# A change to a kernel

A Trainium2 kernel in raw Bass. Each change is traced through the code before it is run; then its result is given, and at the end why.

## The inputs

From the reference program:

~~~python
kernel_name = 'mk_recurrent_d1_jaxref_r4_5720d6'
~~~

The reference program's inputs, by name, type and shape:

~~~text
L0_attn_x: float32 [2, 2048, 256]
L0_attn_Ws: float32 [16, 256]
L0_attn_bs: float32 [16]
L0_attn_Wi: float32 [16, 256]
L0_attn_bi: float32 [16]
L0_attn_Wo: float32 [256, 16]
L0_attn_bo: float32 [256]
L0_attn_Wg: float32 [256, 256]
L0_attn_bg: float32 [256]
L0_attn_ln_w: float32 [256]
L0_attn_ln_b: float32 [256]
L0_attn_A: float32 [16, 16]
L0_ffn_input_ids: int32 [2, 128]
L0_ffn_gate_w: float32 [16, 256]
L0_ffn_gate_b: float32 [16]
L0_ffn_w13: float32 [16, 256, 256]
L0_ffn_w2: float32 [16, 256, 128]
L0_ffn_w13_s: float32 [256, 256]
L0_ffn_w2_s: float32 [256, 128]
~~~

## The kernel

This version passes the check below. Parts that the changes do not touch are left out, as marked.

~~~python
import concourse.bass as bass
from concourse import mybir
from contextlib import ExitStack
import numpy as np
PHASE_TILES = (12, 8, 12)
GROUP_TILES = (4, 4, 4, 8, 4, 4, 4)
EXPERTS, CHOICES, TILES = 16, 4, 32
FULL_FIRST = PHASE_TILES[0] * CHOICES - EXPERTS + 1
FULL_SECOND = (PHASE_TILES[0] + PHASE_TILES[1]) * CHOICES - 2 * EXPERTS + 1
MAIN_PAGES = TILES * CHOICES
PAGES = MAIN_PAGES + EXPERTS
def recurrent_gated_moe(nc: bass.Bass, x, w13t, w2t, router_wt, router_b, gate_wt, gate_b_row, state_wt, input_wt,
# ... lines 13 to 17 left out
    P = 128
    T, D = x.shape
    KD = D // P
    NT = T // P
    E = router_wt.shape[2]
    N = rec_at.shape[0]
    F = w2t.shape[0]
# ... lines 25 to 43 left out
    PAIRS = [*range(E, E + OPEN_AT, 2), *range(0, E, 2), *range(E + OPEN_AT, PAGES, 2)]
    NPAIR = len(PAIRS)
# ... lines 46 to 65 left out
    SLOTS = 3
    ORDER_E = (E, *range(E))
    RS = 2 * E
    NHALF = NT // 2
    HK = 3 * N + 3
# ... lines 71 to 76 left out
    X_RING, XN_RING = 4, 6
    XB_RING, YS_RING, AHEAD = 6, 5, 5
    H_BEHIND, DOWN_BEHIND = 1, 3
    PASSES_OF_PAIRS = NPAIR + DOWN_BEHIND
    UP_BANKS, INNER_RING = 4, 4
    XB_SHIFT = 2
    FT = 2
    NU = NT // FT
# ... lines 85 to 97 left out
    with ctx:
        def sb(name, shape, dt=f32):
            return ctx.enter_context(nc.sbuf_tensor(name, shape, dt))
        def sem(name):
            return ctx.enter_context(nc.semaphore(name))
# ... lines 103 to 112 left out
        H_rows = x_flat[:, 0:T // 2].bitcast(f16)
# ... lines 114 to 124 left out
        h_parts = xn_flat[:, 0:PW].bitcast(f16).rearrange("p (s b i f) -> p s b i f", s=INNER_RING, b=2, i=2)
# ... lines 126 to 133 left out
        x_blk = st_flat[:, 0:XB_RING * PW // 2].bitcast(f16).rearrange("p (r i k t) -> p r i k t", r=XB_RING, i=2, k=KD)
# ... lines 135 to 174 left out
        outw_f, outw_c, outw_rows = sb("outw_f", [P, D]), sb("outw_c", [P, D], f16), sb("outw_rows", [P, D], f16)
# ... lines 176 to 208 left out
        bank = [ctx.enter_context(nc.psum_tensor(f"bank{i}", [P, 512], f32)) for i in range(8)]
        TP, ROUTE, SG, SU, GATE = [bank[0], bank[1]], [bank[2], bank[6]], bank[4], bank[5], bank[7]
        GATES = [GATE, bank[3]]
# ... lines 212 to 215 left out
        GU, YP, SP = [bank[2], bank[3], bank[0], bank[4]], [bank[5], bank[1]], [bank[6], bank[7]]
# ... lines 217 to 250 left out
        xb_in = [sem(f"x_block_in{i}") for i in range(XB_RING)]
# ... lines 252 to 265 left out
                                                             sem("experts_step"))
        w_lo, sh_hidden, sh_lo, gate_pre = sem("w_lo"), sem("sh_hidden"), sem("sh_lo"), sem("gate_pre")
        gate_w_step, gate_b_step, state_step, state_b_step = (sem("gate_w_step"), sem("gate_b_step"), sem("state_step"),
                                                              sem("state_b_step"))
        out_b_step, outw_step, weights_step = sem("out_b_step"), sem("outw_step"), sem("weights_step")
        scan_added = sem("scan_added")
        u_scaled, scan_carry, flag_step, h_lo_state = (sem("u_scaled"), sem("scan_carry"), sem("flag_step"),
                                                       sem("h_lo_state"))
        q_low_done = sem("q_low_done")
        pair_hidden, pair_lo, pair_hT = sem("pair_hidden"), sem("pair_lo"), sem("pair_hT")
        mix_gated, mix_done, combined, product, summed = (sem("mix_gated"), sem("mix_done"), sem("combined"),
                                                          sem("product"), sem("summed"))
        x_normed, x_hi, xT_hi, scored = sem("x_normed"), sem("x_hi"), sem("xT_hi"), sem("scored")
        w_hi, sh_silu_done, sh_hi, gate_done = sem("w_hi"), sem("sh_silu_done"), sem("sh_hi"), sem("gate_done")
        u_made, tanh_done, h_hi_state = sem("u_made"), sem("tanh_done"), sem("h_hi_state")
        pair_silu, pair_hi, pair_y = sem("pair_silu"), sem("pair_hi"), sem("pair_y")
        q_done, silu_done = sem("q_done"), sem("silu_done")
        x_t, logits, ranked, counted, experts_mm = (sem("x_t"), sem("logits"), sem("ranked"), sem("counted"),
# ... lines 284 to 291 stand in the diff
            eng.wait_ge(s, 1)
            eng.sem_inc(s, -1)
        def differs(eng):
            eng.wait_ge(flag_step, 3)
            return eng.value_load(flag[0:1, 0:1], min_val=0, max_val=P * C)
        U_SLOT = 4
        SILU, PRODUCT, ADD, STORE = 6, 7, 8, 11
        SCAN0 = [6, 24]
        SHIFT = {21: 0, 48: 1}
        OUT_SLOT = 43
        CHECK, FALLBACK, PARTS = 50, 54, 55
        UNIT_PAIR = tuple(40 + 10 * c // 3 for c in range(10))
        STATES_SLOT = 86
        RANK_SLOT = {6: 4, 21: 5, 36: 6}
        EXPERT_SLOT = {17: 1, 46: 2}
        CHOOSE_SLOT = {5: 13, 6: 28}
        PAGE_SLOT = {4: 8, 5: 23, 6: 38}
        PASSED_SLOT = {1: 15, 2: 44}
        UNIT_SLOT = {SLOTS * p: c for c, p in enumerate(UNIT_PAIR)}
# ... lines 311 to 316 stand in the diff
                if 0 <= at_ < STEPS[p] // 2 * 3 and at_ % 3 < 2:
                    return p, at_ // 3 * 2 + at_ % 3
            return None
        def unit_place(slot, offset):
            return UNIT_SLOT.get(slot - offset)
        def in_tail(c, offset):
            return c >= len(UNIT_PAIR) or SLOTS * UNIT_PAIR[c] + offset >= SLOTS * PASSES_OF_PAIRS
        def tile_order(c):
            if c < NU - 1:
                return [(k, j) for k in range(TOPK) for j in range(FT)]
            return [(k, j) for j in range(FT) for k in range(TOPK)]
        def xb_at(n):
            return (n + XB_SHIFT) % XB_RING
        def under(n):
# ... lines 331 to 336 stand in the diff
        @block.sync
        def _(eng):
            def load_x(b):
                if b >= X_RING:
                    eng.wait_ge(x_normed, b - X_RING + 1)
                eng.dma_start(x_ring[:, b % X_RING, :, :], x_view[:, b * BT:(b + 1) * BT, :]).then_inc(x_in[b % X_RING], 16)
            def load_weights(n):
                e_idx, i = ORDER_E[n], n % STAGES
                if n >= STAGES:
                    eng.wait_ge(w_lo, n - STAGES + 1)
                eng.dma_start(w_stage[:, i, 0:WG], w13t[:, e_idx, :]).then_inc(w_in[i], 16)
                eng.dma_start(w_stage[:, i, WG:WH], w2t[:, e_idx, :]).then_inc(w_in[i], 16)
            def fill(s, first, end):
                rows = x_slots[first * P:end * P, :].rearrange("(p b) w -> p b w", p=P)
                eng.dma_start(rows, zero_h[:, None, :].to_broadcast([P, end - first, 2 * D])).then_inc(filled[s], 16)
            EARLY = (2, 5)
            def fill_piece(i):
                fill(1 if i < FILLED_AHEAD[1] else 2, *FILL_PIECES[i])
# ... lines 355 to 360 left out
            for g in range(G):
                eng.dma_start(rec_bd[g * N:(g + 1) * N, g * N:(g + 1) * N], rec_at).then_inc(rec_in, 16)
            for n in range(1, STAGES):
                load_weights(n)
            for b in range(X_RING, NB):
                load_x(b)
                if b == X_RING + 1:
                    for i in range(EARLY[0]):
                        fill_piece(i)
            for i in range(EARLY[0], EARLY[1]):
                fill_piece(i)
            for n in range(STAGES, E + 1):
                load_weights(n)
                if STAGES < n <= STAGES + len(FILL_PIECES) - EARLY[1]:
                    fill_piece(EARLY[1] + n - STAGES - 1)
            def load_blocks(n):
                b = PAIRS[n]
# ... lines 378 to 384 stand in the diff
                if n == PHASE_PAIR[2]:
                    eng.wait_ge(filled[0], 16)
                    eng.wait_ge(filled[1], 16 * FILLED_AHEAD[1])
                    eng.wait_ge(filled[2], 16 * (FILLED_AHEAD[2] - FILLED_AHEAD[1]))
                eng.dma_start_transpose(x_blk[:, xb_at(n), :, :, :].rearrange("p i k t -> p (i k) t"),
                                        x_slots[b * P:(b + 2) * P, :]).then_inc(xb_in[n % XB_RING], 16)
            def store_y(n):
                b = PAIRS[n]
                eng.wait_ge(pair_y, n + 1)
                eng.dma_start(ys_view[:, b:b + 2, :], y_ring[:, n % YS_RING, :, :]).then_inc(y_out[n % YS_RING], 16)
            def load_x_again(c):
                r = c % XF_RING
                if c >= XF_RING:
                    eng.wait_ge(summed, c - XF_RING + 1)
                eng.dma_start(x_fin[:, r, :, :], x_view[:, c * FT:(c + 1) * FT, :]).then_inc(xf_in[r], 16)
            def load_x_quiet(c):
                r = c % XM_RING
# ... lines 402 to 410 left out
            def place_states():
                eng.wait_ge(h_stored, 16)
                eng.wait_ge(h_ones, 1)
                for row, i in enumerate((0, 1, 0)):
                    eng.dma_start(H_rows[row * N:(row + 1) * N, :].rearrange("n (g c) -> n g c", g=G),
# ... lines 416 to 419 left out
            def beside(slot):
                if slot == PARTS + 1:
                    store_states()
                if slot == STATES_SLOT:
                    place_states()
                if (c := mix_place(slot, -8)) is not None:
                    load_x_quiet(c)
                if (c := unit_place(slot, -6)) is not None:
                    load_x_again(c)
                if (c := unit_place(slot, STORE)) is not None:
                    store_out(c)
            for n in range(AHEAD):
                load_blocks(n)
            for n in range(PASSES_OF_PAIRS):
                if n >= DOWN_BEHIND + 1:
                    store_y(n - DOWN_BEHIND - 1)
                if n + AHEAD < NPAIR:
                    load_blocks(n + AHEAD)
                beside(SLOTS * n)
                beside(SLOTS * n + 1)
                beside(SLOTS * n + 2)
            store_y(NPAIR - 1)
            for c in range(len(UNIT_PAIR), NU):
# ... lines 443 to 451 left out
        def _(eng):
# ... lines 453 to 488 left out
            def half_pair(h):
# ... lines 490 to 492 left out
                elif m >= DOWN_BEHIND + 4:
                    eng.wait_ge(pair_y, m - DOWN_BEHIND - 3)
# ... lines 495 to 501 left out
            def beside_gather(i):
                h = GATHER_HALF + int(i / PER_HALF_GATHER)
                if h <= 2 * NPAIR:
# ... lines 505 to 540 left out
            eng.memset(H_rows[2 * N:4 * N, :], XS).then_inc(h_ones, 1)
# ... lines 542 to 544 left out
        def _(eng):
# ... lines 546 to 562 left out
            def route_batch(b):
# ... lines 564 to 568 left out
                for i in range(BT):
                    n = b * BT + i
                    at_ = n % NHALF * RS
                    for j, (pa, pw, k) in enumerate(order):
                        mm = eng.matmul(ROUTE[n // NHALF][:, at_:at_ + RS], xT[b][:, pa, k, i * P:(i + 1) * P],
                                        rs_p[:, pw, k, :], start=j == 0, stop=j == len(order) - 1)
                mm.then_inc(logits, 1)
            def rank(g):
# ... lines 577 to 592 left out
                for i in range(nt - 1):
                    mm = eng.matmul(cols[:, (i + 1) * E:].rearrange("p (t e) -> p t e", e=E), ones_h[:, :],
                                    chosen_any[:, t0 + i:t0 + i + 1, :].to_broadcast([P, nt - 1 - i, E]),
                                    start=False, stop=i == nt - 2)
                mm.then_inc(ranked, 1)
            def count(i):
                first, last = ((0, TILE0[1] - 1) if i == 0 else
                               (GRP0[SECOND_GROUP + i - 1], GRP0[SECOND_GROUP + i - 1] + GROUP_TILES[SECOND_GROUP + i - 1] - 1))
                for n in range(first, last + 1):
                    mm = eng.matmul(count_cols(i), ones_h[:, :], chosen_any[:, n, :], start=n == first, stop=n == last)
                mm.then_inc(counted, 1)
# ... lines 604 to 614 left out
            def bias_products():
                eng.wait_ge(state_step, 2)
                eng.wait_ge(lnb_in, 16)
                for k in range(KD):
                    mm = eng.matmul(GATE[:, D:D + 1], state_rep[:, k, :, :].rearrange("p g n -> p (g n)"),
                                    lnb_sb[:, k:k + 1], start=k == 0, stop=k == KD - 1)
                mm.then_inc(state_b_mm, 1)
                eng.wait_ge(gate_b_step, 1)
                eng.wait_ge(gate_in, 16)
                for k in range(KD):
                    mm = eng.matmul(GATE[:, 0:D], lnb_rep[:, k, :], gate_f[:, k, :], start=k == 0, stop=k == KD - 1)
                mm.then_inc(gate_b_mm, 1)
            def gates(b, half):
# ... lines 628 to 637 left out
                for i2 in range(2):
                    i = half * 2 + i2
                    steps = [(k, pz, pw) for k in range(KD) for pz, pw in SPLIT3]
                    for j, (k, pz, pw) in enumerate(steps):
                        mm = eng.matmul(GATES[half][:, i2 * D:(i2 + 1) * D], xT[b][:, pz, k, i * P:(i + 1) * P],
                                        gate_p[:, pw, k, :], start=j == 0, stop=j == len(steps) - 1)
                mm.then_inc(gate_mm, 1)
            def shared_up(b):
# ... lines 646 to 650 left out
                for half, bk, signal in ((0, SG, sh_up_g), (1, SU, sh_up_u)):
                    steps = [(k, px, pw) for k in range(KD) for px, pw in SPLIT3]
                    for j, (k, px, pw) in enumerate(steps):
                        at_w = pw * WH + (2 * k + half) * F
                        mm = eng.matmul(bk[:, :], w_shared[:, at_w:at_w + F], xT[b][:, px, k, :], start=j == 0,
                                        stop=j == len(steps) - 1)
                    mm.then_inc(signal, 1)
# ... lines 658 to 700 left out
            def pair_up(n):
                gu = GU[n % UP_BANKS]
                eng.wait_ge(xb_in[n % XB_RING], 16 * (n // XB_RING + 1))
                if n >= UP_BANKS:
                    eng.wait_ge(pair_hT, n - UP_BANKS + 1)
                elif n == 0:
                    eng.wait_ge(scored, NB)
                    eng.wait_ge(u_scaled, 1)
                elif n == 1:
                    eng.wait_ge(gate_pre, 2 * NB)
                elif n == 2:
                    eng.wait_ge(xT_hi, NB)
                else:
                    eng.wait_ge(sh_silu_done, NB)
                for j in range(2):
                    b = PAIRS[n] + j
                    if b >= E and b % VL == 0:
                        load_experts(b)
                    steps = [(k, px, pw) for k in range(KD) for px, pw in SPLIT3]
                    for i, (k, px, pw) in enumerate(steps):
                        mm = eng.matmul(
# ... lines 722 to 734 stand in the diff
                if n >= 2:
                    eng.wait_ge(pair_y, n - 1)
                elif n == 1:
                    eng.wait_ge(xT_lo, NB)
                for j in range(2):
                    for i, (ph, pw) in enumerate(SPLIT3):
                        mm = eng.matmul(
# ... lines 742 to 748 stand in the diff
                eng.wait_ge(gate_pre, 2 * NB)
                for i in range(BT):
                    t = eng.transpose(GATE[:, i * P:(i + 1) * P], u_tok[:, i, :, :].rearrange("p g n -> p (g n)"),
                                      ident_f[:, :])
                t.then_inc(u_t, 1)
            def scan_step(p, i):
                if p == 0 and i == 0:
                    return
                j = scan_at(p, i)
                if p == 0 and i == 1:
                    eng.wait_ge(rec_in, 16 * G)
                if i:
                    eng.wait_ge(tanh_done, p * WARM + i)
                else:
                    eng.wait_ge(scan_carry, 2)
                h = H[p][:, :, j - 1] if i else start[p - 1][:, :]
                eng.matmul(scan_cols(j), rec_bd[:, :], h, start=True, stop=True).then_inc(scan_mm, 1)
            def scan_shift(p):
                eng.wait_ge(shifted, 1)
                eng.wait_ge(tanh_done, WARM + p * L)
                eng.matmul(SCAN[:, 0:1], shift_f[:, :], H[p][:, C - 1:C, L - 1], start=True, stop=True).then_inc(scan_mm, 1)
            def scan_check():
                eng.wait_ge(flag_step, 2)
                eng.matmul(SCAN[0:1, 1:2], differ_max[:, :], ones_col[:, :], start=True, stop=True).then_inc(flag_mm, 1)
            def general_recurrence():
                v = differs(eng)
                with eng.If(v != 0):
                    with eng.Fori(0, PASSES):
                        for j in range(L):
                            eng.matmul(SCAN[:, 0:C], ident_f[:, :], u_sb[:, :, j], start=True, stop=False)
                            h = H[1][:, :, j - 1] if j else start[1][:, :]
                            eng.matmul(SCAN[:, 0:C], rec_bd[:, :], h, start=False, stop=True).then_inc(fb_sum, 1)
                            take(eng, fb_state)
                        eng.matmul(SCAN[:, C:C + 1], shift_f[:, :], H[1][:, C - 1:C, L - 1], start=True, stop=True)\
                            .then_inc(fb_next, 1)
                        take(eng, fb_copied)
                    eng.sem_inc(fb_end_act, 1)
                    eng.sem_inc(fb_end_dve, 1)
            def out_mix(c):
                if c == 0:
                    eng.wait_ge(h_placed, 16 * 3)
                    eng.wait_ge(br_in, 48)
                else:
# ... lines 792 to 800 stand in the diff
                    eng.wait_ge(page_step, PAGE0[LAST_GROUPS[-1]] + 8)
                    eng.wait_ge(experts_step, NPHASE)
                    eng.wait_ge(sh_hi, NB)
                    eng.wait_ge(sh_lo, NB)
                else:
                    eng.wait_ge(combined, FT * (TOPK * (c - 1) + 1))
                for j in range(FT):
                    n = c * FT + j
# ... lines 809 to 815 stand in the diff
                if slot in RANK_SLOT:
                    rank(RANK_SLOT[slot])
                    count(RANK_SLOT[slot] - SECOND_GROUP + 1)
                if slot in EXPERT_SLOT:
                    experts(EXPERT_SLOT[slot])
                if (place := scan_place(slot)) is not None:
                    scan_step(*place)
                if slot in SHIFT:
                    scan_shift(SHIFT[slot])
                if slot == CHECK:
                    scan_check()
                if slot == FALLBACK:
                    general_recurrence()
                if (c := mix_place(slot, 0)) is not None:
                    out_mix(c)
# ... lines 831 to 847 stand in the diff
        def _(eng):
            def norm_stats(b):
                eng.wait_ge(x_in[b % X_RING], 16 * (b // X_RING + 1))
                for n in range(b * BT, (b + 1) * BT):
                    eng.bn_stats(stats[:, n, :], x_ring[:, b % X_RING, n % BT, :]).then_inc(bn_done, 1)
                for n in range(b * BT, (b + 1) * BT):
                    eng.wait_ge(bn_done, n + 1)
                    eng.bn_aggr(mean_var[:, n, :], stats[:, n, :]).then_inc(bn_agg, 1)
            def norm_scale(g):
                r, base = slice(g * GT, (g + 1) * GT), SCALE_STEPS * g
                v, y, t = mean_var[:, r, 1], rstd2[:, :, r], newton[:, :, r]
                eng.wait_ge(bn_agg, (g + 1) * GT)
                eng.tensor_scalar(var2[:, 0, r], v, 1.0, EPS, ALU.mult, ALU.add).then_inc(scale_step, 1)
                eng.tensor_scalar(var2[:, 1, r], v, 1.0 + EPS, EPS * EPS, ALU.mult, ALU.add).then_inc(scale_step, 1)
                eng.wait_ge(scale_step, base + 2)
                eng.tensor_scalar(t.bitcast(i32), var2[:, :, r].bitcast(i32), 1, None,
                                  ALU.arith_shift_right).then_inc(scale_step, 1)
                eng.wait_ge(scale_step, base + 3)
# ... lines 866 to 1153 left out
            def out_weights():
# ... lines 1155 to 1157 left out
                eng.scalar_tensor_tensor(out=outw_rows[2 * N:4 * N, :], in0=outw_f[2 * N:4 * N, :], scalar=WS,
                                         in1=outw_c[2 * N:4 * N, :], op0=ALU.mult, op1=ALU.subtract).then_inc(outw_step, 1)
                eng.tensor_copy(outw_rows[0:2 * N, :], outw_c[0:2 * N, :]).then_inc(outw_step, 1)
# ... lines 1161 to 1172 left out
            def gates(b, half):
# ... lines 1174 to 1178 left out
                for i2 in range(2):
                    n = b * BT + half * 2 + i2
                    last = eng.scalar_tensor_tensor(out=mix_sb[:, n, :], in0=GATES[half][:, i2 * D:(i2 + 1) * D],
                                                    scalar=z_ratio[:, n:n + 1], in1=gate_bias[:, :], op0=ALU.mult,
                                                    op1=ALU.add)
                last.then_inc(gate_pre, 1)
# ... lines 1185 to 1282 left out
                eng.wait_ge(weights_step, 10)
                eng.tensor_tensor(topk_w[:, :, :], topk_w[:, :, :], norm[:, :, None].to_broadcast([P, NT, TOPK]),
                                  ALU.mult).then_inc(weights_step, 1)
                eng.wait_ge(weights_step, 11)
                eng.tensor_scalar(topk_w[:, :, :], topk_w[:, :, :], ROUTE_SCALE, None, ALU.mult).then_inc(weights_step, 1)
            def scan_sum(p, i):
                if p == 0 and i == 0:
                    return
                j = scan_at(p, i)
                eng.wait_ge(scan_mm, scan_count(p, i))
                eng.tensor_tensor(scan_pre[:, i % 2, :], scan_cols(j), u_sb[:, :, j], ALU.add).then_inc(scan_added, 1)
            def scan_shift(p):
                eng.wait_ge(tanh_done, WARM + p * L)
                eng.tensor_copy(start[p][:, 1:C], H[p][:, 0:C - 1, L - 1]).then_inc(scan_carry, 1)
                eng.wait_ge(scan_mm, scan_count(p, STEPS[p]))
                eng.tensor_copy(start[p][:, 0:1], SCAN[:, 0:1]).then_inc(scan_carry, 1)
            def scan_check():
                eng.wait_ge(scan_carry, 4)
                eng.tensor_tensor(differ[:, :], start[0][:, :], start[1][:, :], ALU.not_equal).then_inc(flag_step, 1)
                eng.wait_ge(flag_step, 1)
                eng.tensor_reduce(differ_max[:, :], differ[:, :], AX.X, ALU.add).then_inc(flag_step, 1)
                eng.wait_ge(flag_mm, 1)
                eng.tensor_copy(flag[:, :], SCAN[0:1, 1:2]).then_inc(flag_step, 1)
            def general_recurrence():
                v = differs(eng)
                with eng.If(v != 0):
                    with eng.Fori(0, PASSES):
                        take(eng, fb_next)
                        eng.tensor_copy(start[1][:, 1:C], H[1][:, 0:C - 1, L - 1])
                        eng.tensor_copy(start[1][:, 0:1], SCAN[:, C:C + 1]).then_inc(fb_copied, 1)
                    take(eng, fb_end_dve)
            def state_parts():
                eng.wait_ge(h_hi_state, 1)
                eng.scalar_tensor_tensor(out=H_p[:, 1, :, :], in0=H[1][:, :, :], scalar=XS, in1=H_p[:, 0, :, :],
                                         op0=ALU.mult, op1=ALU.subtract).then_inc(h_lo_state, 1)
            def pair_up(n):
                nb = 2
                gv = GU[n % UP_BANKS][:, :].rearrange("p (b f) -> p b f", b=2)
                eng.wait_ge(pair_silu, n + 1)
                if n >= 2:
                    eng.wait_ge(pair_lo, n - 1)
                eng.scalar_tensor_tensor(out=h_sb[:, n % 2, 0:nb, :], in0=gv[:, 0:nb, F:2 * F], scalar=DESCALE,
                                         in1=silu_sb[:, n % 2, 0:nb, :], op0=ALU.mult, op1=ALU.mult).then_inc(pair_hidden, 1)
            def pair_split(n):
                nb = 2
                eng.wait_ge(pair_hi, n + 1)
# ... lines 1329 to 1337 stand in the diff
                r, n = c % XM_RING, c * FT + 1
                eng.wait_ge(xm_in[r], 16 * (c // XM_RING + 1))
                eng.tensor_scalar(x_m[:, r, 1, :], x_m[:, r, 1, :], rstd2[:, 0, n:n + 1], q_bias[:, n:n + 1], ALU.mult,
# ... lines 1341 to 1347 stand in the diff
                                         op1=ALU.mult).then_inc(mix_gated, 1)
            def out_mix(c):
                tiles = mix_sb[:, c * FT:(c + 1) * FT, :]
                eng.wait_ge(mix_gated, c + 1)
                eng.wait_ge(q_done, c + 1)
# ... lines 1353 to 1358 stand in the diff
                if k == 0:
                    if c == 0:
                        eng.wait_ge(weights_step, 12)
# ... lines 1362 to 1368 stand in the diff
                                             in1=SP[1][:, j * D:(j + 1) * D] if k == 0 else acc, op0=ALU.mult,
                                             op1=ALU.add).then_inc(combined, 1)
            LAST = NU - 1
            def combine_last(j, k):
# ... lines 1373 to 1379 stand in the diff
                    eng.wait_ge(combined, TOPK * (FT * LAST + j) + k)
                eng.scalar_tensor_tensor(out=acc, in0=fin_y[:, r, j, k, :], scalar=topk_w[:, n, k:k + 1],
                                         in1=acc if k else SP[1][:, j * D:(j + 1) * D], op0=ALU.mult,
                                         op1=ALU.add).then_inc(combined, 1)
            def multiply_last(j):
                tile = mix_sb[:, LAST * FT + j, :]
                eng.wait_ge(silu_done, LAST + 1 + j)
                eng.wait_ge(mix_done, NU)
                eng.tensor_tensor(tile, fin_sum[:, LAST % FIN_RING, j, :], tile, ALU.mult).then_inc(product, 1)
            def add_x_last(j):
                tile = mix_sb[:, LAST * FT + j, :]
                eng.wait_ge(product, LAST + 1 + j)
                eng.wait_ge(xf_in[LAST % XF_RING], 16 * (LAST // XF_RING + 1))
                eng.tensor_tensor(tile, tile, x_fin[:, LAST % XF_RING, j, :], ALU.add).then_inc(summed, 1)
            def multiply(c):
                tiles = mix_sb[:, c * FT:(c + 1) * FT, :]
                eng.wait_ge(silu_done, c + 1)
                eng.wait_ge(mix_done, c + 1)
# ... lines 1398 to 1403 left out
            def beside(slot):
# ... lines 1405 to 1408 left out
                for g, first in CHOOSE_SLOT.items():
# ... lines 1410 to 1417 left out
                for g, first in PAGE_SLOT.items():
# ... lines 1419 to 1421 left out
                        pages_placed(g)
                    if slot == first + 2:
                        route_slots(g)
                    if slot == first + 3:
                        route_rows(g)
                    if slot == first + 4 and g < NGRP - 1:
                        room_left(g)
                for t, first in PASSED_SLOT.items():
                    if slot == first:
                        pages_passed(t)
                    if slot == first + 4:
                        page_experts(t)
                if slot in (51, 54, 57, 60):
                    pick_weights((slot - 51) // 3)
                if slot == 62:
                    route_weights()
                if slot in SHIFT:
                    scan_shift(SHIFT[slot])
                if slot == CHECK:
                    scan_check()
                if slot == FALLBACK:
                    general_recurrence()
                if slot == PARTS:
                    state_parts()
                if (c := mix_place(slot, 0)) is not None:
                    quiet_x(c)
                if (c := mix_place(slot, 1)) is not None:
                    out_gate(c)
                if (c := mix_place(slot, 2)) is not None:
                    out_mix(c)
                for k in range(TOPK):
                    if (c := unit_place(slot, 1 + k)) is not None:
                        combine(c, k)
                if (c := unit_place(slot, PRODUCT)) is not None:
                    multiply(c)
# ... lines 1457 to 1475 stand in the diff
                    if in_tail(c, 1 + k):
                        combine(c, k)
                if c and in_tail(c - 1, PRODUCT):
                    multiply(c - 1)
                if c and in_tail(c - 1, ADD):
                    add_x(c - 1)
                if in_tail(c, TOPK):
                    combine(c, TOPK - 1)
            for k in range(TOPK):
                combine_last(0, k)
            multiply(LAST - 1)
            add_x(LAST - 1)
            for k in range(TOPK - 1):
                combine_last(1, k)
            multiply_last(0)
            add_x_last(0)
            combine_last(1, TOPK - 1)
# ... lines 1493 to 1495 left out
        def _(eng):
# ... lines 1497 to 1510 left out
            def x_norm_values(b):
# ... lines 1512 to 1514 left out
                for i in range(BT):
                    n = b * BT + i
                    last = eng.activation(xn_f[:, b % 2, i, :], x_ring[:, b % X_RING, i, :], ACT.Identity,
                                          bias=xs_bias[:, n:n + 1], scale=xs_scale[:, n:n + 1])
                last.then_inc(x_normed, 1)
# ... lines 1520 to 1593 left out
                u_flat = u_sb[:, :, :].rearrange("p c j -> p (c j)")
                eng.activation(u_flat, GATE[:, :], ACT.Identity, bias=state_bias[:, 0:1], scale=DESCALE).then_inc(u_made, 1)
            def scan_step(p, i):
                j = scan_at(p, i)
                if p == 0 and i == 0:
                    eng.wait_ge(u_made, 1)
                    eng.activation(H[0][:, :, j], u_sb[:, :, j], ACT.Tanh).then_inc(tanh_done, 1)
                    return
                eng.wait_ge(scan_added, p * WARM + i)
                eng.activation(H[p][:, :, j], scan_pre[:, i % 2, :], ACT.Tanh).then_inc(tanh_done, 1)
            def general_recurrence():
                v = differs(eng)
                with eng.If(v != 0):
                    with eng.Fori(0, PASSES):
                        for j in range(L):
                            take(eng, fb_sum)
                            eng.activation(H[1][:, :, j], SCAN[:, 0:C], ACT.Tanh).then_inc(fb_state, 1)
                    take(eng, fb_end_act)
# ... lines 1612 to 1618 stand in the diff
                    eng.wait_ge(x_lo, NB)
                eng.activation(silu_sb[:, n % 2, 0:nb, :], gv[:, 0:nb, 0:F], ACT.Silu, scale=DESCALE).then_inc(pair_silu, 1)
# ... lines 1621 to 1632 stand in the diff
                               ACT.Copy).then_inc(pair_y, 1)
            def quiet_x(c):
                r, n = c % XM_RING, c * FT
                eng.wait_ge(xm_in[r], 16 * (c // XM_RING + 1))
                eng.activation(x_m[:, r, 0, :], x_m[:, r, 0, :], ACT.Identity, bias=q_bias[:, n:n + 1],
                               scale=rstd2[:, 0, n:n + 1]).then_inc(q_done, 1)
            def silu(c):
                s = fin_sum[:, c % FIN_RING, :, :]
                eng.wait_ge(combined, FT * TOPK * (c + 1))
                eng.activation(s, s, ACT.Silu, scale=1.0 / WS).then_inc(silu_done, 1)
            def beside(slot):
                if slot == U_SLOT:
                    u_done()
                if slot == OUT_SLOT + 9:
                    eng.wait_ge(outw_step, 3)
                    for j in range(3):
                        eng.wait_ge(out_b_step, 2 + 2 * j)
                        eng.dma_start(outw_rows[3 * N + j:3 * N + j + 1, :], bias_part[:, j, :]).then_inc(br_in, 16)
                if (place := scan_place(slot)) is not None:
                    scan_step(*place)
                if slot == FALLBACK:
                    general_recurrence()
                if slot == PARTS:
                    eng.wait_ge(flag_step, 3)
                    eng.activation(H_p[:, 0, :, :], H[1][:, :, :], ACT.Copy, scale=XS).then_inc(h_hi_state, 1)
                if (c := mix_place(slot, 0)) is not None:
                    quiet_x(c)
                if (c := unit_place(slot, SILU)) is not None:
# ... lines 1661 to 1676 stand in the diff
            for j in range(FT):
                s = fin_sum[:, (NU - 1) % FIN_RING, j, :]
                eng.wait_ge(combined, TOPK * (FT * (NU - 1) + j + 1))
                eng.activation(s, s, ACT.Silu, scale=1.0 / WS).then_inc(silu_done, 1)
def kernel(**inputs):
    import concourse.bacc as bacc
    from concourse.bass_utils import run_bass_kernel_spmd
    a = {k: np.asarray(v) for k, v in inputs.items()}
    P = 128
    B, S, D = a["L0_attn_x"].shape
    def on_partitions(w):
        return w.reshape(w.shape[0], D // P, P).transpose(2, 1, 0)
    w13 = np.concatenate([a["L0_ffn_w13"], a["L0_ffn_w13_s"][None]])
    w2 = np.concatenate([a["L0_ffn_w2"], a["L0_ffn_w2_s"][None]])
    n_e, gu, _ = w13.shape
    n = a["L0_attn_A"].shape[0]
    arrays = {
        "x": a["L0_attn_x"].reshape(B * S, D),
# ... lines 1695 to 1710 left out
    arrays = {f"in_{k}": np.ascontiguousarray(v) for k, v in arrays.items()}
    nc = bacc.Bacc("TRN2", target_bir_lowering=False, num_devices=1)
    args = [nc.dram_tensor(k, v.shape, mybir.dt.from_np(v.dtype), kind="ExternalInput").ap() for k, v in arrays.items()]
# ... lines 1714 to 1720 left out
~~~

## The check

Each version is built for the chip and then run in the instruction-level simulator with its race detector on. The run must end, and the outputs must be finite and agree with the reference within bounds. A version can fail by a data race, a semaphore race, a deadlock, NaN or inf, wrong values, a read of memory that it has not written, or a refusal by the build. The simulator fills memory that was never written with NaN and refuses most reads of bytes that still belong to an earlier tile.

## Change 1, to the kernel above

~~~diff
--- before.py
+++ after.py
@@ -284,8 +284,8 @@
                                                     sem("experts_mm"))
         sh_up_g, sh_up_u, gate_mm, u_t = sem("sh_up_g"), sem("sh_up_u"), sem("gate_mm"), sem("u_t")
         state_b_mm, gate_b_mm = sem("state_b_mm"), sem("gate_b_mm")
-        scan_mm, flag_mm, mix_mm, sh_down = sem("scan_mm"), sem("flag_mm"), sem("mix_mm"), sem("sh_down")
-        pair_gu, pair_ht, pair_down = sem("pair_gu"), sem("pair_ht"), sem("pair_down")
+        scan_mm, flag_mm, sh_down = sem("scan_mm"), sem("flag_mm"), sem("sh_down")
+        pair_pass = sem("pair_pass")
         fb_sum, fb_state, fb_next, fb_copied, fb_end_act, fb_end_dve = (
             sem(f"fb_{k}") for k in ("sum", "state", "next", "copied", "end_act", "end_dve"))
         def take(eng, s):
@@ -311,6 +311,8 @@
         MIX_SLOT = {93 + 6 * c: c for c in range(NU)}
         def mix_place(slot, offset):
             return MIX_SLOT.get(slot - offset)
+        def mix_pass(c):
+            return next(slot for slot, unit in MIX_SLOT.items() if unit == c) // SLOTS
         def scan_place(slot):
             for p in range(2):
                 at_ = slot - SCAN0[p]
@@ -331,6 +333,8 @@
             first, width = xb_at(n) * PW // 2, PW // 2
             stages = range(first // WH, (first + width - 1) // WH + 1)
             return [max(w for w in range(E + 1) if w % STAGES == i) for i in stages]
+        def passed_after(n):
+            return n + 2
         def y_landed(n):
             return 16 * (n // YS_RING + 1)
         block = ctx.enter_context(nc.Block())
@@ -378,7 +382,7 @@
                 if n < XB_RING:
                     eng.wait_ge(w_lo, max(under(n)) + 1)
                 if n >= XB_RING:
-                    eng.wait_ge(pair_gu, n - XB_RING + 1)
+                    eng.wait_ge(pair_pass, passed_after(n - XB_RING - 1))
                 if n in PHASE_PAIR:
                     for batch in PHASE_BATCHES[PHASE_PAIR.index(n)]:
                         eng.wait_ge(x_slotted[batch], 16 * TOPK * BT)
@@ -722,13 +726,13 @@
                             gu[:, j * 2 * F:(j + 1) * 2 * F], x_blk[:, xb_at(n), px, k, j * P:(j + 1) * P],
                             weights_of(b, pw * WH + k * 2 * F, pw * WH + (k + 1) * 2 * F),
                             start=i == 0, stop=i == len(steps) - 1)
-                mm.then_inc(pair_gu, 1)
+                return mm
             def pair_h(n):
                 eng.wait_ge(pair_lo, n + 1)
                 for q in range(4):
                     t = eng.transpose(HT[n % UP_BANKS][:, q * P:(q + 1) * P], h_parts[:, n % INNER_RING, q // 2, q % 2, :],
                                       ident_h[:, :])
-                t.then_inc(pair_ht, 1)
+                return t
             def pair_y_down(n):
                 yp, hT = YP[n % 2], hT_at[n % INNER_RING]
                 eng.wait_ge(pair_hT, n + 1)
@@ -742,7 +746,7 @@
                             yp[:, j * D:(j + 1) * D], hT[:, j, ph, :],
                             weights_of(PAIRS[n] + j, pw * WH + WG, pw * WH + WG + W2),
                             start=i == 0, stop=i == 2)
-                mm.then_inc(pair_down, 1)
+                return mm
             def u_transpose():
                 eng.wait_ge(u_scaled, 2)
                 eng.wait_ge(diagonal, 2)
@@ -792,9 +796,8 @@
                     eng.wait_ge(mix_gated, c)
                 for j in range(FT):
                     n = c * FT + j
-                    mm = eng.matmul(SP[0][:, j * D:(j + 1) * D], H_rows[0:HK, n * P:(n + 1) * P], outw_rows[0:HK, :],
-                                    start=True, stop=True)
-                mm.then_inc(mix_mm, 1)
+                    eng.matmul(SP[0][:, j * D:(j + 1) * D], H_rows[0:HK, n * P:(n + 1) * P], outw_rows[0:HK, :],
+                               start=True, stop=True)
             def shared_down(c):
                 if c == 0:
                     eng.wait_ge(slots_made, NGRP)
@@ -809,7 +812,8 @@
                     for i, (ph, pw) in enumerate(SPLIT3):
                         mm = eng.matmul(SP[1][:, j * D:(j + 1) * D], sh_hT[:, ph, n * P:(n + 1) * P],
                                         w_shared[:, pw * WH + WG:pw * WH + WG + W2], start=i == 0, stop=i == 2)
-                mm.then_inc(sh_down, 1)
+                if c >= len(UNIT_PAIR):
+                    mm.then_inc(sh_down, 1)
             def beside(slot):
                 if slot == 1:
                     u_transpose()
@@ -831,17 +835,18 @@
                 if (c := unit_place(slot, 0)) is not None:
                     shared_down(c)
             gates(NB - 1, 1)
-            pair_up(0)
+            pair_up(0).then_inc(pair_pass, 1)
             for n in range(PASSES_OF_PAIRS):
                 beside(SLOTS * n)
                 if n + 1 < NPAIR:
-                    pair_up(n + 1)
+                    last = pair_up(n + 1)
                 beside(SLOTS * n + 1)
                 if 0 <= n - H_BEHIND < NPAIR:
-                    pair_h(n - H_BEHIND)
+                    last = pair_h(n - H_BEHIND)
                 beside(SLOTS * n + 2)
                 if n >= DOWN_BEHIND:
-                    pair_y_down(n - DOWN_BEHIND)
+                    last = pair_y_down(n - DOWN_BEHIND)
+                last.then_inc(pair_pass, 1)
             for c in range(len(UNIT_PAIR), NU):
                 shared_down(c)
         @block.vector
@@ -1329,9 +1334,7 @@
                 eng.tensor_tensor(h_parts[:, n % INNER_RING, 0:nb, 1, :], h_sb[:, n % 2, 0:nb, :],
                                   h_parts[:, n % INNER_RING, 0:nb, 0, :], ALU.subtract).then_inc(pair_lo, 1)
             def pair_h(n):
-                eng.wait_ge(pair_ht, n + 1)
-                if n >= INNER_RING:
-                    eng.wait_ge(pair_down, n - INNER_RING + 1)
+                eng.wait_ge(pair_pass, passed_after(n + H_BEHIND))
                 eng.tensor_copy(hT_at[n % INNER_RING].rearrange("p b i f -> p (b i f)"),
                                 HT[n % UP_BANKS]).then_inc(pair_hT, 1)
             def quiet_x(c):
@@ -1341,7 +1344,7 @@
                                   ALU.add).then_inc(q_low_done, 1)
             def out_gate(c):
                 tiles = mix_sb[:, c * FT:(c + 1) * FT, :].rearrange("p n d -> p (n d)")
-                eng.wait_ge(mix_mm, c + 1)
+                eng.wait_ge(pair_pass, passed_after(mix_pass(c)))
                 if c == 0:
                     eng.wait_ge(gate_done, 2 * NB)
                 eng.scalar_tensor_tensor(out=tiles, in0=tiles, scalar=1.0, in1=SP[0][:, :], op0=ALU.add,
@@ -1353,6 +1356,11 @@
                 eng.wait_ge(q_low_done, c + 1)
                 eng.scalar_tensor_tensor(out=tiles, in0=tiles, scalar=0.5 * DESCALE, in1=x_m[:, c % XM_RING, :, :],
                                          op0=ALU.mult, op1=ALU.add).then_inc(mix_done, 1)
+            def shared_products(c):
+                if c < len(UNIT_PAIR):
+                    eng.wait_ge(pair_pass, passed_after(UNIT_PAIR[c]))
+                else:
+                    eng.wait_ge(sh_down, c - len(UNIT_PAIR) + 1)
             def combine(c, k):
                 r = c % FIN_RING
                 eng.wait_ge(y_in[r][k], 16 * FT * (c // FIN_RING + 1))
@@ -1362,7 +1370,7 @@
                 for j in range(FT):
                     n, acc = c * FT + j, fin_sum[:, r, j, :]
                     if k == 0:
-                        eng.wait_ge(sh_down, c + 1)
+                        shared_products(c)
                     else:
                         eng.wait_ge(combined, FT * (TOPK * c + k - 1) + j + 1)
                     eng.scalar_tensor_tensor(out=acc, in0=fin_y[:, r, j, k, :], scalar=topk_w[:, n, k:k + 1],
@@ -1373,7 +1381,7 @@
                 r, n, acc = LAST % FIN_RING, LAST * FT + j, fin_sum[:, LAST % FIN_RING, j, :]
                 if j == 0 and k == 0:
                     eng.wait_ge(y_last, 16 * TOPK)
-                    eng.wait_ge(sh_down, LAST + 1)
+                    shared_products(LAST)
                 if j:
                     eng.wait_ge(y_in[r][k], 16 * (FT * (LAST // FIN_RING) + 1))
                 if k:
@@ -1457,19 +1465,19 @@
                 if (c := unit_place(slot, ADD)) is not None:
                     add_x(c)
             pair_up(0)
+            pair_split(0)
             for n in range(PASSES_OF_PAIRS):
                 if (step := scan_place(SLOTS * n)) is not None:
                     scan_sum(*step)
                 beside(SLOTS * n)
                 if (step := scan_place(SLOTS * n + 1)) is not None:
                     scan_sum(*step)
+                if 0 <= n - H_BEHIND < NPAIR:
+                    pair_h(n - H_BEHIND)
                 if n + 1 < NPAIR:
                     pair_up(n + 1)
-                if n < NPAIR:
-                    pair_split(n)
+                    pair_split(n + 1)
                 beside(SLOTS * n + 1)
-                if 0 <= n - H_BEHIND < NPAIR:
-                    pair_h(n - H_BEHIND)
                 beside(SLOTS * n + 2)
             for c in range(len(UNIT_PAIR) - 1, NU - 1):
                 for k in range(TOPK - 1):
@@ -1612,7 +1620,7 @@
             def pair_up(n):
                 nb = 2
                 gv = GU[n % UP_BANKS][:, :].rearrange("p (b f) -> p b f", b=2)
-                eng.wait_ge(pair_gu, n + 1)
+                eng.wait_ge(pair_pass, passed_after(n - 1))
                 if n >= 2:
                     eng.wait_ge(pair_hidden, n - 1)
                 elif n == 0:
@@ -1621,12 +1629,10 @@
             def pair_split(n):
                 nb = 2
                 eng.wait_ge(pair_hidden, n + 1)
-                if n >= INNER_RING:
-                    eng.wait_ge(pair_ht, n - INNER_RING + 1)
                 eng.activation(h_parts[:, n % INNER_RING, 0:nb, 0, :], h_sb[:, n % 2, 0:nb, :], ACT.Copy).then_inc(pair_hi, 1)
             def pair_y_out(n):
                 nb = 2
-                eng.wait_ge(pair_down, n + 1)
+                eng.wait_ge(pair_pass, passed_after(n + DOWN_BEHIND))
                 if n >= YS_RING:
                     eng.wait_ge(y_out[n % YS_RING], y_landed(n - YS_RING))
                 eng.activation(y_ring[:, n % YS_RING, 0:nb, :].rearrange("p b d -> p (b d)"), YP[n % 2][:, 0:nb * D],
@@ -1661,16 +1667,17 @@
                     silu(c)
             gates(NB - 1, 1)
             pair_up(0)
+            pair_split(0)
             for n in range(PASSES_OF_PAIRS):
                 beside(SLOTS * n)
                 if n + 1 < NPAIR:
                     pair_up(n + 1)
-                if n < NPAIR:
-                    pair_split(n)
                 beside(SLOTS * n + 1)
-                beside(SLOTS * n + 2)
                 if n >= DOWN_BEHIND:
                     pair_y_out(n - DOWN_BEHIND)
+                if n + 1 < NPAIR:
+                    pair_split(n + 1)
+                beside(SLOTS * n + 2)
             for c in range(len(UNIT_PAIR) - 1, NU - 1):
                 if in_tail(c, SILU):
                     silu(c)
~~~

### Trace

1. The hunks, in order.
 - Semaphores: `mix_mm`, `pair_gu`, `pair_ht` and `pair_down` go; `pair_pass` comes.
 - Helpers: `mix_pass(c)` and `passed_after(n) = n + 2` are added.
 - Sync `load_blocks`: the `x_blk` ring wait moves from `pair_gu` to `pair_pass`.
 - Tensor `pair_up`, `pair_h`, `pair_y_down`: they return the last instruction and no longer increment (GU, HT and YP banks).
 - Tensor `out_mix`: loses its increment (SP[0]). `shared_down` increments only for `c >= len(UNIT_PAIR)` (SP[1]).
 - Tensor loop: one increment for `pair_up(0)`, then one per pass on `last`.
 - Vector `pair_h`: one wait replaces two (`hT_at`, HT). `out_gate`, `combine` and `combine_last` wait through `pair_pass` or `shared_products`.
 - Vector loop: `pair_split(0)` moves to the prologue; `pair_h` now stands before `pair_up(n + 1)`; `pair_split(n + 1)` follows.
 - Scalar: `pair_up`, `pair_split` and `pair_y_out` waits change; the loop is reordered in the same way.

2. Counting `pair_pass`. `pair_up(0).then_inc(pair_pass, 1)` gives 1. Pass 0 ends with `last.then_inc(pair_pass, 1)` on `pair_up(1)`, giving 2. Pass 1 puts it on `pair_h(0)`, giving 3. Pass 3 puts it on `pair_y_down(0)`, giving 5. After pass n the value is n + 2, which matches `passed_after`. `PAGES` is 128 + 16 = 144, taken in twos, so NPAIR is 72 and passes run 0 to 74. The last carries `pair_y_down(71)` and ends at 76. All increments sit on one engine's matmuls, and the Trainium skill states that matmuls start and complete in program order, so a threshold covers every earlier matmul.

3. Do the replaced data waits still cover their buffers?
 - `load_blocks(n)`, n = 6: `passed_after(-1)` = 1, so `pair_up(0)` is done and its ring slot is free. For n = 20, `passed_after(13)` = 15; pass 13 holds `pair_up(14)`, the previous user of that slot. Closed.
 - Scalar `pair_up(n)` waits n + 1, the end of pass n - 1, which issued `pair_up(n)`. Closed by `last = pair_up(n + 1)`.
 - Scalar `pair_split(n)` lost the wait on the transpose of n - 4. It follows scalar `pair_up(n)`, whose wait covers pass n - 1 and so `pair_h(n - 2)`. The `h_parts` reuse is covered.
 - Vector `pair_h(n)` waits n + 3, the end of pass n + 1: it contains `pair_h(n)` and `pair_y_down(n - 2)`, so the readers of `hT_at[n % 4]` from n - 4 are finished.
 - `pair_y_out(n)` waits n + 5, the end of pass n + 3, which ends in `pair_y_down(n)`. Closed.

4. Does the ring of pair work itself close on itself? Tensor pass n needs `pair_hT` of n - 3, `pair_lo` of n - 1 and `pair_y` of n - 5. Vector `pair_h(n - 3)` runs in its iteration n - 2 and waits for pass n - 2. Vector `pair_split(n - 1)` is also in iteration n - 2. `pair_y_out(n - 5)` is in scalar iteration n - 2. All rest on the end of pass n - 2, so the pair work alone advances.

5. The new coarse point is the end of a pass. Vector iteration n blocks at `pair_h(n - H_BEHIND)` with `eng.wait_ge(pair_pass, passed_after(n + H_BEHIND))`, which is pass n's end. Only `beside(SLOTS * n)` and the two `scan_sum` calls precede it; `beside(3n + 1)` and `beside(3n + 2)` follow. Scalar blocks likewise at `pair_up(n + 1)`. On tensor, `beside(3n + 1)` and `beside(3n + 2)` stand before `last.then_inc`. So the question is whether any tensor side work in slots 3n + 1 or 3n + 2 needs vector or scalar side work of those same slots.
 - Scan steps: for slots 6 and 7, the tensor step at 7 needs the tanh at 6, which scalar does in `beside(6)` before its block. The sum at slot 3n + 1 is called by vector before `pair_h`. Closed.
 - `RANK_SLOT` keys 6, 21, 36 and `SHIFT` 21, 48 are pass starts. Closed.
 - `EXPERT_SLOT` 17 is in pass 5; `PASSED_SLOT` 15 is `beside(15)`, before vector's block in pass 5. Slot 46 is pass 15, and its partner 44 is pass 14.
 - `u_transpose` at slot 1 waits `u_scaled` 2; the line that makes it is left out, so nothing is concluded.
 - `CHECK` = 50 = 3·16 + 2: the last slot of pass 16. This one stays open.

6. Pass 16 by hand. Before it, `pair_pass` is 15 + 2 = 17. Tensor runs `beside(48)`, `pair_up(17)`, `beside(49)`, `pair_h(15)`, then `beside(50)`. There `if slot == CHECK: scan_check()` executes `eng.wait_ge(flag_step, 2)`.

 Those increments come from vector's `scan_check`: `ALU.not_equal).then_inc(flag_step, 1)` and the reduction after it. Vector calls that from its own `if slot == CHECK`, in `beside(SLOTS * n + 2)` of n = 16. Ahead of it, in the same iteration, vector runs `pair_h(15)`, which waits `passed_after(16)` = 18.

 The 18th increment is on `last = pair_y_down(n - DOWN_BEHIND)`, that is `pair_y_down(13)`, issued by tensor after `beside(50)`. Tensor therefore waits for vector's `flag_step`, and vector waits for tensor's end of pass.

7. Is there an escape? `differs` waits `flag_step` for 3, and vector `scan_check` supplies exactly 1, 2 and 3, so no earlier producer fits those counts. Scalar in iteration 16 is also stopped, at `pair_up(17)`, for value 18. `last` cannot be an earlier instruction here, because n = 16 satisfies `n >= DOWN_BEHIND`. In the version before, vector `pair_h(15)` waited for `pair_ht` 16, raised by the transpose that tensor issues before `beside(50)`, so vector could reach its check. The cycle is new and does not depend on timing.

8. The remaining places. `FALLBACK` = 54 is a pass start on all three engines. `MIX_SLOT` 93 + 6c starts a pass, and `out_gate` one slot later waits for that pass's end, which vector has already met at its pair work. Unit slots are pass starts, and `combine(c, 0)` at slot + 1 is likewise safe. For c = 10 onward `sh_down` counts from 1, matching `c - len(UNIT_PAIR) + 1`. No second fault appears.

9. Weighing. The buffer orders of step 3 hold, so no data race is seen ahead of pass 16, and the increments of `pair_pass` are ordered. The cycle of steps 6 and 7 is met on every schedule at pass 16: tensor stays at `flag_step >= 2` and vector at `pair_pass >= 18`. The forecast is a deadlock.

Verdict before the run: it deadlocks (chance of passing: 3 in 100).

### Result

The version deadlocked.

~~~text
DeadlockException: Deadlock detected!
simulate(): machine quiescent with 10 timeline(s) still parked — deadlock:
  Core 0: PE waits for DVE, DVE waits for PE.
  The program has branches, so an instruction said to be still to come may never run.
  Core 0: PE is stuck at I-4247 (Matmult, kernel.py:776): flag_step (Sem200) is 0 and must be >= 2. DVE I-10698 (TensorTensor, kernel.py:1306) would add 1, but comes 10 instructions after I-10679, where DVE is stuck; 2 more instructions would add to it.
  Core 0: DVE is stuck at I-10679 (TensorCopy, kernel.py:1338): pair_pass (Sem241) is 17 and must be >= 18. PE I-4279 (Matmult, kernel.py:745) would add 1, but comes 11 instructions after I-4247, where PE is stuck; 58 more instructions would add to it.
  Core 0: SP is stuck at I-208 (DMACopy, kernel.py:398): pair_y (Sem224) is 13 and must be >= 14. ACT I-12100 (Activation, kernel.py:1638) would add 1, but comes 3 instructions after I-12096, where ACT is stuck; 58 more instructions would add to it.
  Core 0: PL is stuck at I-1046 (RegisterMove, just before kernel.py:519): pair_silu (Sem222) is 17 and must be >= 18. ACT I-12097 (Activation, kernel.py:1628) would add 1, but comes 1 instruction after I-12096, where ACT is stuck; 54 more instructions would add to it.
  Core 0: ACT is stuck at I-12096 (EventSemaphore, just before kernel.py:1628): pair_pass (Sem241) is 17 and must be >= 18. PE I-4279 (Matmult, kernel.py:745) would add 1, but comes 11 instructions after I-4247, where PE is stuck; 58 more instruction
~~~

## Trying a fix

Steps 5 to 7 found it. PE at I-4247 needs `flag_step` 2 and sees 0; DVE at I-10679, in `pair_h(15)`, needs `pair_pass` 18 and sees 17. `CHECK` = 50 falls behind DVE's pass-end wait; moving it to 51 puts both checks at a pass start.

~~~diff
--- before.py
+++ after.py
@@ -300,5 +300,5 @@
         SHIFT = {21: 0, 48: 1}
         OUT_SLOT = 43
-        CHECK, FALLBACK, PARTS = 50, 54, 55
+        CHECK, FALLBACK, PARTS = 51, 54, 55
         UNIT_PAIR = tuple(40 + 10 * c // 3 for c in range(10))
         STATES_SLOT = 86
~~~

Slot 51 is `beside(SLOTS * 17)`: DVE reaches it after pass 16, before `pair_h(15 + 1)`, so `flag_step` can rise while PE waits. `FALLBACK` at 54 still follows. New is that PE also waits behind `pick_weights(0)`, likely a chain of DVE's own. The ACT waits at slot 52 rest on producers partly left out; a second cycle there is the main risk, but likely they ran earlier. Chance of passing: 84 in 100.

The patched version passed the check.

The run confirms that moving `CHECK` to 51 removes the cycle and that nothing later blocks in that run; the patched version was not run on a chip. It cures the fault and keeps the merged `pair_pass`. Ahead of `pair_up(18)`, PE now waits behind `pick_weights(0)` and DVE's two check steps. That chain and the producers for ACT's slot 52 were guesses at left-out lines; neither blocked.

## Why change 1 failed

An engine executes its waits in program order, as the code and the message show; that rule decides the case. A chip would hang too: the Trainium skill's hang page lists an unsatisfiable set of semaphore waits as a usual cause (not run).

The trace in hindsight. Steps 6 and 7 decided it and hold: the message gives the values they forecast, and ACT is parked as step 7 says. Step 2's end value of 76 agrees with it: one increment named plus 58 more on top of 17. Step 5's pairing of `EXPERT_SLOT` with `PASSED_SLOT` rested on the left-out body of `experts`, and `u_transpose` was left open; the run got past slots 1, 17 and 46, so none of them blocked. Step 5 is too broad for passes 0 to 2: there the increment rides on `pair_up(1)` or on the last transpose of `pair_h`, issued ahead of `beside(3n + 2)`, and in pass 0 ahead of `u_transpose` too. Step 8 found no second fault, and the patched version, which moves only the check by one slot, agrees by passing.

To carry over. When several semaphores are merged into one increment at the end of a pass, check each side call an engine makes before that increment: it must not wait for work another engine does only after waiting for the same or a later pass to end.
